# A change to a kernel

A Trainium2 kernel in raw Bass. Each change is traced through the code before it is run; then its result is given, and at the end why.

## The inputs

From the reference program:

~~~python
kernel_name = 'mk_vit_tower_cls_d2_tok_img1024_r4_af2195'
~~~

The reference program's inputs, by name, type and shape:

~~~text
x: float32 [32, 3, 96, 96]
cls_tok: float32 [1, 1, 256]
L0_tok_W: float32 [768, 256]
L0_tok_b: float32 [256]
L0_attn_Wq: float32 [256, 256]
L0_attn_bq: float32 [256]
L0_attn_Wk: float32 [256, 256]
L0_attn_bk: float32 [256]
L0_attn_Wv: float32 [256, 256]
L0_attn_bv: float32 [256]
L0_attn_dist_emb: float32 [511, 16]
L0_attn_Wo: float32 [256, 256]
L0_attn_bo: float32 [256]
L0_attn_ln_gamma: float32 [256]
L0_attn_ln_beta: float32 [256]
L0_ffn_ln1_g: float32 [256]
L0_ffn_ln1_b: float32 [256]
L0_ffn_ln2_g: float32 [256]
L0_ffn_ln2_b: float32 [256]
L0_ffn_Wq: float32 [256, 256]
L0_ffn_bq: float32 [256]
L0_ffn_Wk: float32 [256, 256]
L0_ffn_bk: float32 [256]
L0_ffn_Wv: float32 [256, 256]
L0_ffn_bv: float32 [256]
L0_ffn_Wo: float32 [256, 256]
L0_ffn_bo: float32 [256]
L0_ffn_Wr: float32 [256, 8]
L0_ffn_br: float32 [8]
L0_ffn_e_w1: float32 [8, 256, 1024]
L0_ffn_e_b1: float32 [8, 1024]
L0_ffn_e_w2: float32 [8, 1024, 256]
L0_ffn_e_b2: float32 [8, 256]
L1_attn_Wq: float32 [256, 256]
L1_attn_bq: float32 [256]
L1_attn_Wk: float32 [256, 256]
L1_attn_bk: float32 [256]
L1_attn_Wv: float32 [256, 256]
L1_attn_bv: float32 [256]
L1_attn_Wo: float32 [256, 256]
L1_attn_bo: float32 [256]
L1_attn_m: float32 [16]
L1_ffn_qw: float32 [256, 256]
L1_ffn_qb: float32 [256]
L1_ffn_kw: float32 [256, 64]
L1_ffn_kb: float32 [64]
L1_ffn_vw: float32 [256, 64]
L1_ffn_vb: float32 [64]
L1_ffn_ow: float32 [256, 256]
L1_ffn_ob: float32 [256]
L1_ffn_gate_w: float32 [256, 8]
L1_ffn_w1: float32 [8, 256, 512]
L1_ffn_w2: float32 [8, 512, 256]
L1_ffn_norm1_w: float32 [256]
L1_ffn_norm2_w: float32 [256]
~~~

## The kernel

This version passes the check below. Parts that the changes do not touch are left out, as marked.

~~~python
from contextlib import ExitStack
import numpy as np
import concourse.bass as bass
from concourse import mybir
F32 = mybir.dt.float32
I32, U32 = mybir.dt.int32, mybir.dt.uint32
ALU = mybir.AluOpType
ACT = mybir.ActivationFunctionType
AX = mybir.AxisListType
IMAGES, PER = 32, 3
GROUPS = -(-IMAGES // PER)
PATCH, SIDE = 16, 6
SEQ = SIDE * SIDE + 1
TOK = PER * SEQ
PAD = -(-TOK // 16) * 16
COL = 64
# ... lines 17 to 19 left out
E, HEADS, HD = 256, 16, 16
CT = E // 128
# ... lines 22 to 28 left out
REL_CUTS = (0, 37, 73)
HPC = 3
CHUNKS = -(-HEADS // HPC)
EXPERTS = 8
F0, F1 = 1024, 512
CAPACITY = int(1.25 * IMAGES * SEQ * 2 / EXPERTS)
LAST_REAL = (IMAGES - (GROUPS - 1) * PER) * SEQ
# ... lines 36 to 45 stand in the diff
MASKED = -1e30
ROWS = ["a_bo", "a_g", "a_b", "f_bo", "l_bq", "l_bk", "l_bv", "l_bo", "g_ob", "g_n1", "g_n2"]
COLS = ["a_bq", "a_bk", "a_bv", "f_g1", "f_b1", "f_g2", "f_b2", "f_bq", "f_bk", "f_bv",
# ... lines 49 to 51 left out
def build_tower(nc, A):
    ctx = ExitStack()
    with ctx:
        def sb(name, shape, dtype=F32):
            return ctx.enter_context(nc.sbuf_tensor("sb_" + name, shape, dtype))
        def sem(name):
            return ctx.enter_context(nc.semaphore(name))
        banks8 = ctx.enter_context(nc.psum_tensor("banks", [128, 8, 512], F32))
        bank = [banks8[:, i, :] for i in range(8)]
        ident = sb("ident", [128, 128])
# ... lines 62 to 69 left out
        before_all = sb("before", [PAD, TOK])
        before = before_all[0:TOK, :]
# ... lines 72 to 77 left out
        slot_base_all = sb("slot_base", [PAD, 2, EXPERTS])
        slot_base = slot_base_all[0:TOK]
        real_all = sb("real", [PAD, 1])
# ... lines 81 to 94 left out
        b_up = [sb(f"b_up{i}", [128, F0 // 128]) for i in range(BUFS)]
        b_dn = [sb(f"b_dn{i}", [TILE, E]) for i in range(BUFS)]
# ... lines 97 to 99 left out
        def col(name, c):
            return cols[:, COLS.index(name), c:c + 1]
        def mat(name, c, lo=0, hi=E):
# ... lines 103 to 125 left out
        order = sb("order", [TOK, GROUPS, EXPERTS])
# ... lines 127 to 134 stand in the diff
        x_T = sb("x_T", [128, CT, CHUNK])
# ... lines 136 to 147 stand in the diff
            return t[:, bass.ds(g * width, width)]
# ... lines 149 to 229 left out
        s_rows = sem("s_rows")
        s_idle = sem("s_idle")
        s_init = sem("s_init")
        s_weights = [sem(f"s_weights{i}") for i in range(BUFS)]
# ... lines 234 to 241 stand in the diff
                     XS=XS_dram[i])
            for n in ("listed", "links", "plan", "up", "act",
                      "x_rows", "xT_psum", "x_T", "down", "y", "stored", "back", "added"):
# ... lines 245 to 247 left out
        m0, m1 = mixture(0, F0), mixture(1, F1)
# ... lines 249 to 254 left out
        RING = 4
        s_fin_stat = sem("s_fin_stat")
        s_fin_rstd = sem("s_fin_rstd")
# ... lines 258 to 264 stand in the diff
        A_MATS, F_MATS = 4, 8
        rows_in = A["rows"].rearrange("r e -> (r e)").partition_broadcast(128)
        embed_loads = [(wtok[:], A["wtok"])]
        rel_loads = [(ident[:], A["c_ident"]), (base_all[:], A["base"]), (cols[:], A["cols"]),
                     (mats[:, 0:A_MATS], A["mats"][:, 0:A_MATS]), (relq[:], A["relq"]), (relk[:], A["relk"]),
                     (head_of_row[:], A["c_head_of_row"]), (third_of_head_all[:], A["c_third"]),
                     (rows_all[:].rearrange("p r e -> p (r e)"), rows_in)]
        causal_loads = [(mats[:, A_MATS:F_MATS], A["mats"][:, A_MATS:F_MATS]), (causal_all[:], A["c_causal"]),
# ... lines 273 to 279 stand in the diff
        def idle_element():
            carriers[0] += 1
            return idle[0:1, carriers[0] - 1:carriers[0]]
        def carry_dve():
            nc.vector.memset(idle_element(), 0.0)
        def carry_pool():
            nc.gpsimd.tensor_tensor(idle_element(), half[0:1, :], half[0:1, :], ALU.add)
        def carry_pe(free):
# ... lines 288 to 315 stand in the diff
                eng.dma_start(dst, src[bass.ds(e, 1)].rearrange("o p n -> p (o n)")).then_inc(done, 16)
            if M is m0:
                eng.dma_start(b_up[b][:], A["eb1"][bass.ds(e, 1)].rearrange("o p n -> p (o n)")).then_inc(done, 16)
                eng.dma_start(b_dn[b][:], A["eb2"][bass.ds(e, 1)].rearrange("o n -> (o n)").partition_broadcast(TILE))\
                    .then_inc(done, 16)
        @block.sync
        def _(sp):
            def load(pairs, done):
                for dst, src in pairs:
                    sp.dma_start(dst, src).then_inc(done, 16)
            def send_relative(n):
# ... lines 327 to 330 left out
                for i, way in enumerate(("q", "k")):
                    sp.wait_ge(s_qe_out[i], 16 * (n + 1))
                    src = rel_scratch[way]
# ... lines 334 to 347 left out
            def relative_block(n, last=False):
                if not last:
                    sp.wait_ge(s_tok, n + 1)
                    at = bass.ds(n + 1, 1)
                    sp.dma_start(patches_flat, A["xT"][at].rearrange("o p k t -> p (o k t)")).then_inc(s_patch, 16)
                send_relative(n)
            sp.dma_start(patches_flat, A["xT"][0].rearrange("p k t -> p (k t)")).then_inc(s_patch, 16)
# ... lines 355 to 359 left out
            load_expert(sp, m0, 0, 0, s_weights[0])
            load_expert(sp, m0, 1, 1, s_weights[1])
# ... lines 362 to 404 stand in the diff
                    sp.dma_start(A["out"][top:end, lo * E:hi * E], H[top:end, lo * E:hi * E]).then_inc(s_out, 16)
            sp.wait_ge(s_out, 16 * 2 * len(SPANS))
        @block.tensor
        def _(pe):
# ... lines 409 to 588 left out
            output(a2, m, "f")
# ... lines 590 to 648 stand in the diff
                pe.wait_ge(ln["s_xin"], n + 1)
# ... lines 650 to 652 left out
                last.then_inc(ln["s_xT_psum"], 1)
# ... lines 654 to 734 left out
            pe.wait_ge(m1["s_position"], GROUPS + n)
# ... lines 736 to 742 stand in the diff
                act.wait_ge(L["s_xT_psum"], L["at"] + n + 1)
                nc.scalar.activation(L["xT"][:].rearrange("p c t -> p (c t)"), L["in_psum"], ACT.Copy)\
                    .then_inc(L["s_xT"], 1)
            def copy_three(L, n):
                nc.scalar.activation(
                    L["x3"].rearrange("p c j (r k) -> p (c j) r k", r=HPC),
                    L["in_psum"].rearrange("p (cj k) -> p cj k", k=SEQ)[:, :, None, :]
                    .to_broadcast([128, CT * PER, HPC, SEQ]), ACT.Copy).then_inc(L["s_x3"], 1)
            def copy_scaled(L, n, p):
                act.wait_ge(L["s_xT_psum"], L["at"] + n + 1)
                src = L["in_psum"]
                for c in range(CT):
                    last = nc.scalar.activation(L["xT"][:, c, :], src[:, c * TOK:(c + 1) * TOK], ACT.Identity,
                                                bias=col(p + "_b1", c), scale=col(p + "_g1", c))
                last.then_inc(L["s_xT"], 1)
                for c in range(CT):
                    last = nc.scalar.activation(
# ... lines 760 to 762 left out
                        bias=col(p + "_b1", c), scale=col(p + "_g1", c))
# ... lines 764 to 811 left out
            def distances(n):
                for i in range(2):
                    for part in range(2):
                        u = 2 * i + part
                        lo, hi = REL_CUTS[part], REL_CUTS[part + 1]
# ... lines 817 to 822 left out
            def normed_T(n):
                act.wait_ge(s_nT_psum, n + 1)
                for c in range(CT):
                    last = nc.scalar.activation(nT[:, c, :], a2["b"][0][:, c * TOK:(c + 1) * TOK], ACT.Identity,
                                                bias=col("f_b2", c), scale=col("f_g2", c))
                last.then_inc(s_nT, 1)
                act.wait_ge(a2["s_in2"], n + 1)
                act.dma_start(X_dram[bass.ds(n * PAD, PAD)], a2["work2_pad"][:]).then_inc(s_rows, 16)
# ... lines 831 to 842 stand in the diff
                act.wait_ge(M["s_listed"], 32 * n)
                nc.scalar.activation(rows_out[0:TOK, :], L["work2"][:], ACT.Copy).then_inc(s_copied, 1)
            def first_layer(n, causal=True, last=False, routed=True):
                m = n - 1
                queries_keys(a1, n, "a_bq", "a_bk")
                distances(n)
                spread_queries(a1, n)
                if causal:
                    copy_scaled(a2, m, "f")
                    if routed:
                        gate_exps(m - 1)
                    queries_keys(a2, m, "f_bq", "f_bk")
                    if routed:
                        rows_copied(m0, a2, m - 1)
                    exps(a2, m)
                    probs_T(a2, m)
                exps(a1, n)
                if causal:
                    ctx_out(a2, m)
                    ctx_T(a2, m, "f_bv")
                probs_T(a1, n)
                ctx_out(a1, n)
                if not last:
                    copy_in(a1, n + 1)
                ctx_T(a1, n, "a_bv")
                if not last:
                    copy_three(a1, n + 1)
                if causal:
                    normed_T(m)
            act.wait_ge(s_const, 16 * N_CONST)
            act.wait_ge(s_zeroed, 1)
            act.wait_ge(s_padded, 1)
# ... lines 875 to 886 stand in the diff
# ... lines 887 to 892 left out
# ... lines 893 to 917 stand in the diff
            nc.scalar.activation(inv_scale[:, 1, :], inv_scale[:, 0, :], ACT.Exp, scale=-float(np.log(SEQ)))\
                .then_inc(s_scale, 1)
            def cos_1(n):
                act.wait_ge(ln["s_xT_psum"], n + 1)
# ... lines 922 to 979 left out
# ... lines 980 to 986 stand in the diff
# ... lines 987 to 1032 left out
            def shift(L, n, extra):
# ... lines 1034 to 1037 left out
                if extra == "rel":
                    ins = nc.vector.tensor_tensor(o, s, relb[:, 0, :].rearrange("p (k g h) -> p g k h", g=HALVES, h=HC),
                                                  ALU.add)
                elif extra == "causal":
                    ins = nc.vector.tensor_tensor(o, s, causal[:, None, :, None].to_broadcast(
# ... lines 1043 to 1218 left out
            def first_layer(n, causal=True, last=False, routed=True):
                m = n - 1
                if causal:
                    causal_pre(m, routed)
                keys(a1, n)
                values(a1, n)
                if causal:
                    keys(a2, m)
                    values(a2, m)
                    shift(a2, m, "causal")
                    normalise(a2, m)
                dve.wait_ge(s_relsum, n + 1)
                shift(a1, n, "rel")
                if not last:
                    rel_embed(n + 1, n)
                normalise(a1, n)
                if not last:
                    rel_norm(n + 1)
                if causal:
                    causal_post(m)
                    causal_norm(m)
                    if routed:
                        positions(m0, m - 1)
                        gates0(m - 1)
                rel_post(n)
                if not last:
                    assert link_no["rel"] == DVE_LINKS["rel"] + 2
                    link_no["rel"] = 2
# ... lines 1247 to 1256 left out
            def mlink(ins):
                moe_links[0] += 1
                ins.then_inc(s_links, 1)
                dve.wait_ge(s_links, moe_links[0])
            def entries(link_, k):
# ... lines 1262 to 1267 left out
                link_(nc.vector.tensor_reduce(tie_of[:], order_pos[:], AX.X, ALU.add))
# ... lines 1269 to 1282 stand in the diff
                def tie_link(ins):
                    links[0] += 1
# ... lines 1285 to 1291 stand in the diff
                                                         of_chosen[:, :, e - 1:e], ALU.add))
                    for k in range(2, EXPERTS):
                        entries(tie_link, k)
# ... lines 1295 to 1301 stand in the diff
                            h = H[:, g * E:(g + 1) * E]
                            dve.wait_ge(s_tie_listed, 16 * (TIE_LISTED + at + 1))
# ... lines 1304 to 1316 left out
            causal_norm(m)
# ... lines 1318 to 1364 stand in the diff
            def cos_pre(n):
                carry_dve()
# ... lines 1367 to 1451 left out
            gqa_normed(m)
# ... lines 1453 to 1459 stand in the diff
                dve.wait_ge(s_both[k][i], 16 * (hi - lo))
                for g in range(lo, hi):
# ... lines 1462 to 1465 left out
            def last_statistics(i):
                lo, hi = SPANS[i]
# ... lines 1468 to 1476 left out
            def last_rows(i):
                lo, hi = SPANS[i]
# ... lines 1479 to 1493 left out
        def _(pool):
# ... lines 1495 to 1533 left out
            def wait_alone():
                pool.sem_inc(s_idle, 1)
            def place_rows(M, n):
# ... lines 1537 to 1539 left out
                for k in range(2):
                    pool.indirect_dma_start(
                        out=M["XS"], out_offset=bass.IndirectOffsetOnAxis(ap=slot_now[:, k:k + 1], axis=0),
# ... lines 1543 to 1582 stand in the diff
                            pool.wait_ge(s_tie_links, TIE_LINKS + at)
                            gather(y_back[0][:], m0, slot[:, g * EXPERTS + k:g * EXPERTS + k + 1], s_tie_listed)
                    pool.wait_ge(s_tie_links, TIE_LINKS + TIE_ROWS)
                pool.nop()
            def get_back(n, first=False):
# ... lines 1588 to 1590 left out
                nc.gpsimd.tensor_copy(slot_get[:], slot[:, bass.ds(n * EXPERTS, 2)]).then_inc(s_slot_get, 1)
# ... lines 1592 to 1603 left out
            def first_layer(n, causal=True, last=False, routed=True):
                m = n - 1
                if causal:
                    causal_rstd(m)
                rel_biases(n)
                if causal:
                    causal_bias(m)
                rel_sum(n)
                if not last:
                    rel_rstd(n + 1, n)
                if causal:
                    causal_rstd2(m)
                rel_rstd2(n)
                if causal:
                    end_links(a2)
                if causal and routed:
                    place_rows(m0, m - 1)
                if not last:
                    assert link_no["rel"] == POOL_LINKS["rel"] + 1
                    link_no["rel"] = 1
            rel_rstd(0)
# ... lines 1625 to 1631 stand in the diff
            causal_rstd(m)
            causal_bias(m)
            place_rows(m0, m - 1)
            causal_rstd2(m)
# ... lines 1636 to 1642 stand in the diff
                pool.wait_ge(ln["s_stat"], n + 1)
# ... lines 1644 to 1665 left out
            def second_layer(n, gqa=True, last=False, routed=True):
# ... lines 1667 to 1677 left out
                if gqa:
                    gqa_rstd2(m)
                    assert link_no["gqa"] == POOL_LINKS["gqa"] + 1
                    link_no["gqa"] = 1
# ... lines 1682 to 1688 stand in the diff
            m = GROUPS - 1
# ... lines 1690 to 1704 left out
            def last_scales(k):
                lo, hi = SPANS[k]
# ... lines 1707 to 1722 left out
def _layout(i):
# ... lines 1724 to 1759 left out
    last = emb.shape[0] // 2
# ... lines 1761 to 1780 left out
    a["c_before"] = (t[:, None] < t[:TOK]).astype(f)
    expert = np.arange(EXPERTS)
# ... lines 1783 to 1788 stand in the diff
def kernel(**inputs):
# ... lines 1790 to 1793 left out
    A = {n: nc.dram_tensor("in_" + n, v.shape, mybir.dt.from_np(v.dtype), kind="ExternalInput").ap()
         for n, v in arrays.items()}
    A["out"] = nc.dram_tensor("out", (TOK, GROUPS * E), F32, kind="ExternalOutput").ap()
# ... lines 1797 to 1800 left out
~~~

## The check

Each version is built for the chip and then run in the instruction-level simulator with its race detector on. The run must end, and the outputs must be finite and agree with the reference within bounds. A version can fail by a data race, a semaphore race, a deadlock, NaN or inf, wrong values, a read of memory that it has not written, or a refusal by the build. The simulator fills memory that was never written with NaN and refuses most reads of bytes that still belong to an earlier tile.

## Change 1, to the kernel above

~~~diff
--- before.py
+++ after.py
@@ -36,10 +36,11 @@
 TILE = 128
 PARTS = 3
 CHUNK = PARTS * TILE
-CHUNKS_OF = (-(-IMAGES * SEQ // CHUNK), -(-CAPACITY // CHUNK))
+TILES0 = -(-IMAGES * SEQ // TILE)
 BUFS = 2
-SLOTS = tuple(n * CHUNK for n in CHUNKS_OF)
-EXTRA = CHUNKS_OF[0] - 1
+SLOTS = ((TILES0 + 1) * TILE, CHUNK)
+assert CAPACITY <= CHUNK
+EMPTY = ((0, 4), (4, 10), (10, 16), (16, 22))
 SPANS = ((0, 4), (4, 8), (8, 11))
 FAR = 2 ** 20
 EPS, EPS_A, EPS_R = 1e-5, 1e-12, 1e-6
@@ -127,8 +128,12 @@
         order_pos = sb("order_pos", [TOK, GROUPS, EXPERTS])
         picked = sb("picked", [TOK, GROUPS, EXPERTS])
         tie_of = sb("tie_of", [TOK, GROUPS])
-        rare_f = sb("rare_f", [1, 2])
-        rare_flag = sb("rare", [1, 1], I32)
+        plan_f = sb("plan_f", [1, 2, EXPERTS + 1])
+        plan = sb("plan", [1, 2, EXPERTS + 1], I32)
+        ties_f = sb("ties_f", [1, 1])
+        ties = sb("ties", [1, 1], I32)
+        over = sb("over", [1, EXPERTS, TILES0 - 1])
+        fulls = sb("fulls", [1, TILES0 - 1])
         x_rows = sb("x_rows", [TILE, PARTS, E])
         y_rows = sb("y_rows", [TILE, PARTS, E])
         y_back = [sb(f"y_back{i}", [PAD, E]) for i in range(2)]
@@ -136,12 +141,13 @@
         w_up = [sb(f"w_up{i}", [128, CT * F0]) for i in range(2)]
         w_dn = [sb(f"w_dn{i}", [128, F0 // 128 * E]) for i in range(2)]
         mid_flat = sb("mid", [128, 2 * REL * HEADS + 2 * HS])
-        mid = mid_flat[:, 0:F0 // 128 * CHUNK].rearrange("p (f t) -> p f t", t=CHUNK)
+        mids = [mid_flat[:, 0:w // 128 * n].rearrange("p (f t) -> p f t", t=n) for w, n in ((F0, TILE), (F1, CHUNK))]
         spare_halves = [w[0:PAD, F1 * CT + i * E:F1 * CT + (i + 1) * E] for w in (*w_up, *w_dn) for i in range(4)]
         spare_mid = [mid_flat[0:PAD, F1 // 128 * CHUNK + i * E:F1 // 128 * CHUNK + (i + 1) * E] for i in range(6)]
         y_both = (spare_halves[0:GROUPS], (spare_halves + spare_mid)[GROUPS:2 * GROUPS])
         X_dram = nc.dram_tensor("X_dram", [GROUPS * PAD, E], F32, kind="Internal").ap()
         XS_dram = [nc.dram_tensor(f"XS_dram{i}", [EXPERTS * SLOTS[i], E], F32, kind="Internal").ap() for i in range(2)]
+        SPARE_dram = nc.dram_tensor("SPARE_dram", [TILE, E], F32, kind="Internal").ap()
         rel_scratch = {n: nc.dram_tensor("scratch_" + n, [PAD, REL * HEADS], F32, kind="Internal").ap()
                        for n in ("q", "k")}
         def of_group(t, g, width=E):
@@ -234,8 +240,7 @@
         s_tie_links = sem("s_tie_links")
         s_tie_listed = sem("s_tie_listed")
         TIE_ROWS = (EXPERTS - 2) * GROUPS
-        PER_GROUP = EXPERTS + 1
-        TIE_LISTED = 1 + PER_GROUP * GROUPS
+        TIE_LISTED = (EXPERTS - 1) * GROUPS
         TIE_LINKS = EXPERTS + 6 * (EXPERTS - 2)
         def mixture(i, width):
             M = dict(i=i, at=GROUPS * i, tag=f"moe{i}", width=width, nf=width // 128, slots=SLOTS[i],
@@ -258,7 +263,6 @@
         s_fin_rows = sem("s_fin_rows")
         s_fin = sem("s_fin")
         s_out = sem("s_out")
-        s_spare_weights = sem("s_spare_weights")
         s_both = [[sem(f"s_both{k}{i}") for i in range(len(SPANS))] for k in range(2)]
         fin = dict(st=sb("fin_st", [TOK, GROUPS, 6]), mv=sb("fin_mv", [TOK, GROUPS, 2]),
                               va=sb("fin_va", [TOK, GROUPS]), rs=sb("fin_rs", [TOK, GROUPS]))
@@ -273,7 +277,7 @@
                         (wr0[:], A["wr0"]), (br0_all[:], A["br0"].partition_broadcast(128))]
         late_loads = [(mats[:, F_MATS:], A["mats"][:, F_MATS:]), (of_image_all[:], A["c_of_image"]),
                       (same_head[:], A["c_same_head"]), (before_all[:], A["c_before"]), (rev8_all[:], A["c_rev8"]),
-                      (slot_base_all[:], A["c_slot_base"]), (real_all[:], A["c_real"]),
+                      (slot_base_all[:], A["c_slot_base"]), (real_all[:], A["c_real"]), (fulls[:], A["c_fulls"]),
                       (wr1[:], A["wr1"])]
         N_CONST, N_REST = len(rel_loads), len(causal_loads) + len(late_loads)
         carriers = [0]
@@ -288,28 +292,49 @@
             nc.tensor.matmul(free[0:1, 0:1], ident[:, 0:1], ident[:, 0:1], start=True, stop=True)
         def rel_banks(u):
             return 2 * (u % 2)
-        def rare(eng):
-            return eng.value_load(rare_flag[0:1, 0:1], min_val=0, max_val=EXPERTS * IMAGES * SEQ)
-        def spare_chunks(eng, start, chunk):
-            with eng.If(rare(eng) > 0):
-                with eng.Fori(0, EXPERTS) as e:
-                    start(e)
-                    for t in range(EXTRA):
-                        chunk(e, t, EXPERTS + EXTRA * e + t)
-                    eng.nop()
-            eng.nop()
-        def rows_of(M, at):
-            return M["XS"][at].rearrange("(p t) d -> p t d", t=PARTS)
-        def chunk_rows(M, e, t=0):
-            at = e * M["slots"] + t * CHUNK
-            if isinstance(at, int):
-                return rows_of(M, slice(at, at + CHUNK))
-            return rows_of(M, bass.ds(nc.s_assert_within(at, 0, EXPERTS * M["slots"] - CHUNK), CHUNK))
+        def tied(eng):
+            return eng.value_load(ties[0:1, 0:1], min_val=0, max_val=EXPERTS * IMAGES * SEQ)
+        def tiles_in_all(eng):
+            return eng.value_load(plan[0:1, 1, EXPERTS:EXPERTS + 1], min_val=EXPERTS, max_val=TILES0 * EXPERTS)
+        def is_first(t):
+            return isinstance(t, int) and t == 0
+        def walk(eng, tile, unroll=False):
+            def expert(i, b):
+                e = BUFS * i + b
+                n = eng.value_load(plan[0:1, 0, bass.ds(e, 1)], min_val=1, max_val=TILES0)
+                at = eng.value_load(plan[0:1, 1, bass.ds(e, 1)], min_val=0, max_val=TILES0 * EXPERTS)
+                tile(i, b, e, 0, at)
+                if unroll:
+                    with eng.If(n > 1):
+                        tile(i, b, e, 1, at + 1)
+                        with eng.If(n > 2):
+                            tile(i, b, e, 2, at + 2)
+                            with eng.If(n > 3):
+                                with eng.Fori(3, TILES0) as t:
+                                    with eng.If(n > t):
+                                        tile(i, b, e, t, at + t)
+                                    eng.nop()
+                            eng.nop()
+                        eng.nop()
+                else:
+                    with eng.Fori(1, TILES0) as t:
+                        with eng.If(n > t):
+                            tile(i, b, e, t, at + t)
+                        eng.nop()
+            with eng.Fori(0, EXPERTS // BUFS) as i:
+                for b in range(BUFS):
+                    expert(i, b)
+                eng.nop()
+        def tile_rows(e, t):
+            at = nc.s_assert_within(e * SLOTS[0] + t * TILE, 0, EXPERTS * SLOTS[0] - TILE)
+            return XS_dram[0][bass.ds(at, TILE)]
+        def chunk_rows(e):
+            return XS_dram[1][e * CHUNK:(e + 1) * CHUNK].rearrange("(p t) d -> p t d", t=PARTS)
         block = ctx.enter_context(nc.Block())
         LOADS = (4, 2)
-        def weights_there(M, e):
+        def weights_there(M, i):
             before_ = 0 if M is m0 else LOADS[0] * EXPERTS // BUFS
-            return 16 * (before_ + LOADS[M["i"]] * (e // BUFS + 1))
+            return 16 * (before_ + LOADS[M["i"]] * (i + 1))
         def load_expert(eng, M, e, b, done):
             up, down = (A["e_w1"], A["e_w2"]) if M is m0 else (A["g_w1"], A["g_w2"])
             for dst, src in ((w_up[b][:, 0:CT * M["width"]], up), (w_dn[b][:, 0:M["nf"] * E], down)):
@@ -362,43 +387,47 @@
             with sp.Fori(1, GROUPS - 1) as n:
                 relative_block(n)
             relative_block(GROUPS - 1, last=True)
-            def rows_in(M, e):
-                sp.dma_start(x_rows[:], chunk_rows(M, e)).then_inc(M["s_x_rows"], 16)
-            def token_rows(M):
-                if M is m0:
-                    sp.wait_ge(M["s_plan"], 1)
-                    with sp.If(rare(sp) > 0):
-                        sp.wait_ge(s_tie_listed, 16 * TIE_LISTED)
-                    sp.nop()
+            def rows_placed(M):
                 sp.wait_ge(M["s_listed"], 16 * 2 * GROUPS)
-                rows_in(M, 0)
+            def walked_rows():
+                def next_weights(e, b, u):
+                    sp.wait_ge(m0["s_y"], u + 1)
+                    load_expert(sp, m0, nc.s_assert_within(e + 1, 2, EXPERTS - 1), 1 - b, s_weights[1 - b])
+                def tile(i, b, e, t, u):
+                    sp.wait_ge(m0["s_xT_psum"], u + 1)
+                    sp.dma_start(x_rows[:, 0, :], tile_rows(e, t)).then_inc(m0["s_x_rows"], 16)
+                    if is_first(t):
+                        with sp.If(i > 0) if b == 0 else sp.If(i < EXPERTS // BUFS - 1):
+                            next_weights(e, b, u)
+                        sp.nop()
+                sp.wait_ge(m0["s_plan"], 1)
+                with sp.If(tied(sp) > 0):
+                    sp.wait_ge(s_tie_listed, 16 * TIE_LISTED)
+                sp.nop()
+                rows_placed(m0)
+                walk(sp, tile)
+                u = tiles_in_all(sp)
+                sp.wait_ge(m0["s_xT_psum"], u + 1)
+                sp.dma_start(x_rows[:, 0, :], XS_dram[0][0:TILE]).then_inc(m0["s_x_rows"], 16)
+                sp.wait_ge(m0["s_y"], u + 1)
+            def chunked_rows():
+                def rows_in(e):
+                    sp.dma_start(x_rows[:], chunk_rows(e)).then_inc(m1["s_x_rows"], 16)
+                rows_placed(m1)
+                rows_in(0)
                 for e in range(EXPERTS):
                     if e + 1 < EXPERTS:
-                        sp.wait_ge(M["s_xT_psum"], e + 1)
-                        rows_in(M, e + 1)
-                    sp.wait_ge(M["s_y"], 2 * (e + 1))
-                    sp.dma_start(chunk_rows(M, e), y_rows[:]).then_inc(M["s_stored"], 16)
+                        sp.wait_ge(m1["s_xT_psum"], e + 1)
+                        rows_in(e + 1)
+                    sp.wait_ge(m1["s_y"], 2 * (e + 1))
+                    sp.dma_start(chunk_rows(e), y_rows[:]).then_inc(m1["s_stored"], 16)
                     if e + BUFS < EXPERTS:
-                        load_expert(sp, M, e + BUFS, e % BUFS, s_weights[e % BUFS])
-                sp.wait_ge(M["s_stored"], 16 * EXPERTS)
-            def spare_start(e):
-                sp.wait_ge(m0["s_y"], 2 * (EXTRA * e + EXPERTS))
-                sp.sem_inc(s_idle, 1)
-                load_expert(sp, m0, e, 0, s_spare_weights)
-            def spare_rows(e, t, u):
-                sp.wait_ge(m0["s_xT_psum"], u)
-                sp.sem_inc(s_idle, 1)
-                sp.dma_start(x_rows[:], chunk_rows(m0, e, t + 1)).then_inc(m0["s_x_rows"], 16)
-                sp.wait_ge(m0["s_y"], 2 * u + 2)
-                sp.sem_inc(s_idle, 1)
-                sp.dma_start(chunk_rows(m0, e, t + 1), y_rows[:]).then_inc(m0["s_stored"], 16)
-                sp.wait_ge(m0["s_stored"], 16 * u + 16)
-                sp.sem_inc(s_idle, 1)
-            token_rows(m0)
-            spare_chunks(sp, spare_start, spare_rows)
+                        load_expert(sp, m1, e + BUFS, e % BUFS, s_weights[e % BUFS])
+                sp.wait_ge(m1["s_stored"], 16 * EXPERTS)
+            walked_rows()
             load_expert(sp, m1, 0, 0, s_weights[0])
             load_expert(sp, m1, 1, 1, s_weights[1])
-            token_rows(m1)
+            chunked_rows()
             for lo, hi in SPANS:
                 sp.wait_ge(s_fin, hi)
                 for top, end in ((0, WHOLE), (WHOLE, TOK)):
@@ -590,59 +619,84 @@
             router_T(a2, bank[4], m, a2["s_in2"], a2["work2"], s_nT_psum)
             pe.wait_ge(m0["s_position"], m)
             router(logits0_psum, m, s_nT, nT, wr0, s_log)
-            def rows_T(M, u):
-                pe.wait_ge(M["s_x_rows"], 16 * u + 16)
-                for c in range(CT):
-                    for t in range(PARTS):
-                        last = nc.tensor.transpose(bank[4 + c][:, t * TILE:(t + 1) * TILE],
-                                                   x_rows[:, t, c * 128:(c + 1) * 128], ident[:, :])
-                last.then_inc(M["s_xT_psum"], 1)
-            def ups(M, b, u, first=False):
-                nf, width = M["nf"], M["width"]
-                pe.wait_ge(M["s_x_T"], u + 1)
-                for f in range(nf):
-                    if not (first and f < RING):
-                        pe.wait_ge(M["s_act"], u * nf + f + 1 - RING)
+            def walked():
+                M, nf, width, mid = m0, m0["nf"], m0["width"], mids[0]
+                def rows_T():
                     for c in range(CT):
-                        at = c * width + f * 128
-                        last = nc.tensor.matmul(bank[f % RING][:, 0:CHUNK], w_up[b][:, at:at + 128], x_T[:, c, :],
-                                                start=(c == 0), stop=(c == CT - 1))
-                    last.then_inc(M["s_up"], 1)
-            def downs(M, b, u, t):
-                nf = M["nf"]
-                for f in range(nf):
-                    if t == 0:
-                        pe.wait_ge(M["s_act"], u * nf + f + 1)
-                    last = nc.tensor.matmul(bank[6 + t // 2][:, t % 2 * E:(t % 2 + 1) * E],
-                                            mid[:, f, t * TILE:(t + 1) * TILE], w_dn[b][:, f * E:(f + 1) * E],
+                        last = nc.tensor.transpose(bank[4][:, c * TILE:(c + 1) * TILE], x_rows[:, 0, c * 128:(c + 1) * 128],
+                                                   ident[:, :])
+                    last.then_inc(M["s_xT_psum"], 1)
+                def down(b, u, f):
+                    pe.wait_ge(M["s_act"], RING + u * nf + f + 1)
+                    return nc.tensor.matmul(bank[5][:, 0:E], mid[:, f, :], w_dn[b][:, f * E:(f + 1) * E],
                                             start=(f == 0), stop=(f == nf - 1))
-                if t > 0:
-                    last.then_inc(M["s_down"], 1)
-            def experts(M):
-                rows_T(M, 0)
+                def tile(i, b, e, t, u):
+                    if is_first(t):
+                        pe.wait_ge(s_weights[b], weights_there(M, i))
+                    pe.wait_ge(M["s_x_T"], u + 1)
+                    for f in range(nf):
+                        pe.wait_ge(M["s_act"], RING + u * nf + f - 3)
+                        for c in range(CT):
+                            at = c * width + f * 128
+                            last = nc.tensor.matmul(bank[f % RING][:, 0:TILE], w_up[b][:, at:at + 128], x_T[:, c, 0:TILE],
+                                                    start=(c == 0), stop=(c == CT - 1))
+                        last.then_inc(M["s_up"], 1)
+                        if f == 2:
+                            pe.wait_ge(M["s_y"], u + 1)
+                        if f >= 2:
+                            down(b, u, f - 2)
+                    pe.wait_ge(M["s_x_rows"], 16 * (u + 2))
+                    carry_pe(bank[4])
+                    rows_T()
+                    down(b, u, nf - 2)
+                    down(b, u, nf - 1).then_inc(M["s_down"], 1)
+                pe.sem_inc(M["s_xT_psum"], 1)
+                pe.wait_ge(M["s_x_rows"], 16)
+                rows_T()
+                walk(pe, tile, unroll=True)
+            def chunked():
+                M, nf, width, mid = m1, m1["nf"], m1["width"], mids[1]
+                def rows_T(u):
+                    pe.wait_ge(M["s_x_rows"], 16 * u + 16)
+                    for c in range(CT):
+                        for t in range(PARTS):
+                            last = nc.tensor.transpose(bank[4 + c][:, t * TILE:(t + 1) * TILE],
+                                                       x_rows[:, t, c * 128:(c + 1) * 128], ident[:, :])
+                    last.then_inc(M["s_xT_psum"], 1)
+                def ups(b, u):
+                    pe.wait_ge(M["s_x_T"], u + 1)
+                    for f in range(nf):
+                        if u * nf + f >= RING:
+                            pe.wait_ge(M["s_act"], u * nf + f + 1 - RING)
+                        for c in range(CT):
+                            at = c * width + f * 128
+                            last = nc.tensor.matmul(bank[f % RING][:, 0:CHUNK], w_up[b][:, at:at + 128], x_T[:, c, :],
+                                                    start=(c == 0), stop=(c == CT - 1))
+                        last.then_inc(M["s_up"], 1)
+                def downs(b, u, t):
+                    for f in range(nf):
+                        if t == 0:
+                            pe.wait_ge(M["s_act"], u * nf + f + 1)
+                        last = nc.tensor.matmul(bank[6 + t // 2][:, t % 2 * E:(t % 2 + 1) * E],
+                                                mid[:, f, t * TILE:(t + 1) * TILE], w_dn[b][:, f * E:(f + 1) * E],
+                                                start=(f == 0), stop=(f == nf - 1))
+                    if t > 0:
+                        last.then_inc(M["s_down"], 1)
+                rows_T(0)
                 for e in range(EXPERTS):
                     b = e % BUFS
-                    pe.wait_ge(s_weights[b], weights_there(M, e))
-                    ups(M, b, e, first=e == 0)
+                    pe.wait_ge(s_weights[b], weights_there(M, e // BUFS))
+                    ups(b, e)
                     if e:
                         pe.wait_ge(M["s_y"], 2 * e)
-                    downs(M, b, e, 0)
-                    downs(M, b, e, 1)
+                    downs(b, e, 0)
+                    downs(b, e, 1)
                     if e + 1 < EXPERTS:
-                        rows_T(M, e + 1)
-                    downs(M, b, e, 2)
-            def spare_start(e):
-                pe.wait_ge(s_spare_weights, 16 * LOADS[0] * (e + 1))
-            def spare_chunk(e, t, u):
-                rows_T(m0, u)
-                ups(m0, 0, u)
-                pe.wait_ge(m0["s_y"], 2 * u)
-                for t_ in range(PARTS):
-                    downs(m0, 0, u, t_)
+                        rows_T(e + 1)
+                    downs(b, e, 2)
             rank(m0, GROUPS - 1, count=True)
             pe.wait_ge(m0["s_plan"], 1)
-            experts(m0)
-            spare_chunks(pe, spare_start, spare_chunk)
+            walked()
             def cos_block_1(n, first=False):
                 if not first:
                     pe.wait_ge(ln["s_done"], n)
@@ -736,7 +790,7 @@
             output(a3, n, "g")
             gqa_router(n)
             rank(m1, n)
-            experts(m1)
+            chunked()
         @block.scalar
         def _(act):
             def copy_in(L, n):
@@ -831,12 +885,20 @@
             def gate_exps(n):
                 act.wait_ge(s_shifted0, n + 1)
                 nc.scalar.activation(exped[:], shifted[:], ACT.Exp).then_inc(m0["s_exp"], 1)
-            def empty_slots(M):
+            def empty_chunks():
                 size = TILE // 2 * E
                 spare = A["c_spare"]
                 act.dma_start(
-                    M["XS"].rearrange("(e n p) d -> e n (p d)", e=EXPERTS, p=TILE // 2)[:, 0:2 * PARTS],
-                    bass.AP(tensor=spare.tensor, offset=spare.offset, ap=[[0, EXPERTS], [0, 2 * PARTS], [1, size]]))\
+                    XS_dram[1].rearrange("(n p) d -> n (p d)", p=TILE // 2),
+                    bass.AP(tensor=spare.tensor, offset=spare.offset, ap=[[0, EXPERTS * CHUNK // (TILE // 2)], [1, size]]))\
+                    .then_inc(s_init, 16)
+            def empty_slots(k):
+                size = TILE // 2 * E
+                spare = A["c_spare"]
+                lo, hi = EMPTY[k]
+                act.dma_start(
+                    XS_dram[0].rearrange("(e n p) d -> e n (p d)", e=EXPERTS, p=TILE // 2)[:, lo:hi],
+                    bass.AP(tensor=spare.tensor, offset=spare.offset, ap=[[0, EXPERTS], [0, hi - lo], [1, size]]))\
                     .then_inc(s_init, 16)
             def rows_copied(M, L, n):
                 act.wait_ge(L["s_in2"], L["at"] + n + 1)
@@ -875,12 +937,14 @@
             copy_in(a1, 0)
             copy_three(a1, 0)
             first_layer(0, causal=False)
-            empty_slots(m0)
-            first_layer(1, routed=False)
-            with act.Fori(2, GROUPS - 1) as n:
+            empty_slots(0)
+            for n in range(1, len(EMPTY)):
+                first_layer(n, routed=n > 1)
+                empty_slots(n)
+            with act.Fori(len(EMPTY), GROUPS - 1) as n:
                 first_layer(n)
             first_layer(GROUPS - 1, last=True)
-            empty_slots(m1)
+            empty_chunks()
             m = GROUPS - 1
             copy_scaled(a2, m, "f")
             gate_exps(m - 1)
@@ -893,25 +957,25 @@
             normed_T(m)
             rows_copied(m0, a2, m)
             gate_exps(m)
-            def gelu(M, b, u, bias):
-                nf = M["nf"]
-                for f in range(nf):
-                    act.wait_ge(M["s_up"], u * nf + f + 1)
-                    kw = dict(bias=b_up[b][:, f:f + 1]) if bias else {}
-                    nc.scalar.activation(mid[:, f, :], bank[f % RING][:, 0:CHUNK], ACT.Gelu, **kw)\
-                        .then_inc(M["s_act"], 1)
-            def gelus(M, bias):
+            def walked():
+                M, nf = m0, m0["nf"]
+                act.sem_inc(M["s_act"], RING)
+                def tile(i, b, e, t, u):
+                    if is_first(t):
+                        act.wait_ge(s_weights[b], weights_there(M, i))
+                    for f in range(nf):
+                        act.wait_ge(M["s_up"], u * nf + f + 1)
+                        nc.scalar.activation(mids[0][:, f, :], bank[f % RING][:, 0:TILE], ACT.Gelu, bias=b_up[b][:, f:f + 1])\
+                            .then_inc(M["s_act"], 1)
+                walk(act, tile, unroll=True)
+            def chunked():
+                M, nf = m1, m1["nf"]
                 for e in range(EXPERTS):
-                    if bias:
-                        act.wait_ge(s_weights[e % BUFS], weights_there(M, e))
-                    gelu(M, e % BUFS, e, bias)
-            def spare_start(e):
-                act.wait_ge(s_spare_weights, 16 * LOADS[0] * (e + 1))
-            def spare_chunk(e, t, u):
-                gelu(m0, 0, u, True)
-            gelus(m0, True)
-            act.wait_ge(m0["s_plan"], 1)
-            spare_chunks(act, spare_start, spare_chunk)
+                    for f in range(nf):
+                        act.wait_ge(M["s_up"], e * nf + f + 1)
+                        nc.scalar.activation(mids[1][:, f, :], bank[f % RING][:, 0:CHUNK], ACT.Gelu)\
+                            .then_inc(M["s_act"], 1)
+            walked()
             nc.scalar.activation(inv_scale[:, 0, :], cols[:, COLS.index("l_m"), :], ACT.Sigmoid)\
                 .then_inc(s_scale, 1)
             act.wait_ge(s_scale, 1)
@@ -980,7 +1044,7 @@
             ctx_T(a3, m, "g_vb")
             src_T(m)
             sigmoid_exps(m)
-            gelus(m1, False)
+            chunked()
         @block.vector
         def _(dve):
             link_no = {}
@@ -1269,14 +1333,21 @@
                 link_(nc.vector.tensor_scalar(slot_k, tie_of[:], float(FAR), None, ALU.add))
                 link_(nc.vector.tensor_tensor(order_pos[:], picked[:], of(2), ALU.mult))
                 link_(nc.vector.tensor_reduce(gate_k, order_pos[:], AX.X, ALU.add))
-            def plan_rare():
+            def plan_tiles():
+                whole = TILES0 - 1
                 count = count_psum[0:1, :]
-                most, all_ = rare_f[:, 0:1], rare_f[:, 1:2]
-                mlink(nc.vector.tensor_reduce(most, count, AX.X, ALU.max))
-                mlink(nc.vector.tensor_reduce(all_, count, AX.X, ALU.add))
-                mlink(nc.vector.tensor_scalar(most, most, -float(CHUNK), 0.0, ALU.add, ALU.max))
-                mlink(nc.vector.tensor_scalar(all_, all_, -2.0 * IMAGES * SEQ, None, ALU.add))
-                nc.vector.tensor_tensor(rare_flag[:], most, all_, ALU.max).then_inc(m0["s_plan"], 1)
+                tiles, at = (plan_f[0:1, j, :] for j in range(2))
+                mlink(nc.vector.tensor_tensor(over[:], count[:, :, None].to_broadcast([1, EXPERTS, whole]),
+                                              fulls[:, None, 0:whole].to_broadcast([1, EXPERTS, whole]), ALU.is_gt))
+                mlink(nc.vector.tensor_reduce(tiles[:, 0:EXPERTS], over[:], AX.X, ALU.add))
+                mlink(nc.vector.tensor_scalar(tiles[:, 0:EXPERTS], tiles[:, 0:EXPERTS], 1.0, None, ALU.add))
+                mlink(nc.vector.memset(tiles[:, EXPERTS:EXPERTS + 1], 0.0))
+                mlink(nc.vector.memset(at[:, 0:1], 0.0))
+                mlink(nc.vector.tensor_reduce(ties_f[:], count, AX.X, ALU.add))
+                mlink(nc.vector.tensor_scalar(ties[:], ties_f[:], -2.0 * IMAGES * SEQ, None, ALU.add))
+                for e in range(EXPERTS):
+                    mlink(nc.vector.tensor_tensor(at[:, e + 1:e + 2], at[:, e:e + 1], tiles[:, e:e + 1], ALU.add))
+                nc.vector.tensor_copy(plan[:], plan_f[:]).then_inc(m0["s_plan"], 1)
                 dve.wait_ge(m0["s_plan"], 1)
             def tie_entries():
                 links = [0]
@@ -1285,7 +1356,7 @@
                     ins.then_inc(s_tie_links, 1)
                     dve.wait_ge(s_tie_links, links[0])
                 of_chosen = routes[:].rearrange("p (g i e) -> p i g e", g=GROUPS, i=3)[:, 0]
-                with dve.If(rare(dve) > 0):
+                with dve.If(tied(dve) > 0):
                     tie_link(nc.vector.memset(order[:, :, 0:1], 0.0))
                     for e in range(1, EXPERTS):
                         tie_link(nc.vector.tensor_tensor(order[:, :, e:e + 1], order[:, :, e - 1:e],
@@ -1295,7 +1366,7 @@
                     assert links[0] == TIE_LINKS
                 dve.nop()
             def tie_rows():
-                with dve.If(rare(dve) > 0):
+                with dve.If(tied(dve) > 0):
                     for k in range(2, EXPERTS):
                         for g in range(GROUPS):
                             at = (k - 2) * GROUPS + g
@@ -1318,47 +1389,47 @@
             choose0(m, last=True)
             positions(m0, m)
             gates0(m)
-            plan_rare()
+            plan_tiles()
             tie_entries()
-            def rows_in(M, u, bias):
-                dve.wait_ge(M["s_xT_psum"], u + 1)
-                carry_dve()
-                if bias:
+            def walked():
+                M = m0
+                def rows_in():
+                    src = bank[4][:, 0:CT * TILE]
                     for c in range(CT):
-                        last = nc.vector.tensor_scalar(x_T[:, c, :], bank[4 + c][:, 0:CHUNK], col("f_g2", c),
+                        last = nc.vector.tensor_scalar(x_T[:, c, 0:TILE], src[:, c * TILE:(c + 1) * TILE], col("f_g2", c),
                                                        col("f_b2", c), ALU.mult, ALU.add)
-                else:
-                    last = nc.vector.tensor_copy(x_T[:], banks8[:, 4:4 + CT, 0:CHUNK])
-                last.then_inc(M["s_x_T"], 1)
-            def rows_done(M, b, u, bias):
-                for i, (lo, hi) in enumerate(((0, 2), (2, 3))):
-                    dve.wait_ge(M["s_down"], 2 * u + i + 1)
+                    last.then_inc(M["s_x_T"], 1)
+                def tile(i, b, e, t, u):
+                    if is_first(t):
+                        dve.wait_ge(s_weights[b], weights_there(M, i))
+                        carry_dve()
+                    dve.wait_ge(M["s_xT_psum"], u + 3)
                     carry_dve()
-                    src = bank[6 + i][:, 0:(hi - lo) * E].rearrange("p (t d) -> p t d", d=E)
-                    if bias:
-                        last = nc.vector.tensor_tensor(y_rows[:, lo:hi, :], src,
-                                                       b_dn[b][:, None, :].to_broadcast([TILE, hi - lo, E]), ALU.add)
-                    else:
-                        last = nc.vector.tensor_copy(y_rows[:, lo:hi, :], src)
-                    last.then_inc(M["s_y"], 1)
-            def weigh(M, bias):
-                rows_in(M, 0, bias)
+                    rows_in()
+                    dve.wait_ge(M["s_stored"], 16 * (u + 1))
+                    carry_dve()
+                    dve.wait_ge(M["s_down"], u + 1)
+                    nc.vector.tensor_tensor(y_rows[:, 0, :], bank[5][:, 0:E], b_dn[b][:], ALU.add).then_inc(M["s_y"], 1)
+                dve.sem_inc(M["s_y"], 1)
+                dve.wait_ge(M["s_xT_psum"], 2)
+                rows_in()
+                walk(dve, tile)
+            def chunked():
+                M = m1
+                def rows_in(u):
+                    dve.wait_ge(M["s_xT_psum"], u + 1)
+                    nc.vector.tensor_copy(x_T[:], banks8[:, 4:4 + CT, 0:CHUNK]).then_inc(M["s_x_T"], 1)
+                rows_in(0)
                 for e in range(EXPERTS):
                     if e + 1 < EXPERTS:
-                        rows_in(M, e + 1, bias)
-                    if bias:
-                        dve.wait_ge(s_weights[e % BUFS], weights_there(M, e))
+                        rows_in(e + 1)
                     if e:
                         dve.wait_ge(M["s_stored"], 16 * e)
-                    rows_done(M, e % BUFS, e, bias)
-            def spare_start(e):
-                dve.wait_ge(s_spare_weights, 16 * LOADS[0] * (e + 1))
-            def spare_chunk(e, t, u):
-                rows_in(m0, u, True)
-                dve.wait_ge(m0["s_stored"], 16 * u)
-                rows_done(m0, 0, u, True)
-            weigh(m0, True)
-            spare_chunks(dve, spare_start, spare_chunk)
+                    for i, (lo, hi) in enumerate(((0, 2), (2, 3))):
+                        dve.wait_ge(M["s_down"], 2 * e + i + 1)
+                        src = bank[6 + i][:, 0:(hi - lo) * E].rearrange("p (t d) -> p t d", d=E)
+                        nc.vector.tensor_copy(y_rows[:, lo:hi, :], src).then_inc(M["s_y"], 1)
+            walked()
             tie_rows()
             mlink(nc.vector.memset(prefix[:], 0.0))
             add_back(m0, 0, H[:, 0:E])
@@ -1453,7 +1524,7 @@
             logits_in(m)
             choose1(m, last=True)
             gates1(m)
-            weigh(m1, False)
+            chunked()
             dve.wait_ge(s_copied, 2 * GROUPS)
             def last_added(k, i):
                 lo, hi = SPANS[i]
@@ -1543,40 +1614,40 @@
                         in_=rows_out[:], in_offset=None, bounds_check=EXPERTS * M["slots"] - 1,
                         oob_is_err=False).then_inc(M["s_listed"], 16)
             def tie_rows():
-                size = TILE // 2 * E
-                spare = A["c_spare"]
-                with pool.If(rare(pool) > 0):
+                with pool.If(tied(pool) > 0):
                     pool.wait_ge(s_tie_links, TIE_LINKS)
                     pool.wait_ge(s_rows, 16 * GROUPS)
-                    pool.wait_ge(m0["s_listed"], 32 * GROUPS)
-                    pool.dma_start(
-                        m0["XS"].rearrange("(e n p) d -> e n (p d)", e=EXPERTS, p=TILE // 2)[:, 2 * PARTS:],
-                        bass.AP(tensor=spare.tensor, offset=spare.offset,
-                                ap=[[0, EXPERTS], [0, 2 * PARTS * EXTRA], [1, size]])).then_inc(s_tie_listed, 16)
                     for g in range(GROUPS):
-                        done = 16 * (1 + PER_GROUP * g)
-                        pool.wait_ge(s_tie_listed, done)
+                        done = 16 * (EXPERTS - 1) * g
+                        if g:
+                            pool.wait_ge(s_tie_listed, done)
                         pool.dma_start(y_back[0][:], X_dram[g * PAD:(g + 1) * PAD]).then_inc(s_tie_listed, 16)
                         pool.wait_ge(s_tie_listed, done + 16)
-                        for k in range(EXPERTS):
+                        for k in range(2, EXPERTS):
                             pool.indirect_dma_start(
                                 out=m0["XS"],
                                 out_offset=bass.IndirectOffsetOnAxis(ap=slot[:, g * EXPERTS + k:g * EXPERTS + k + 1], axis=0),
                                 in_=y_back[0][:], in_offset=None, bounds_check=EXPERTS * m0["slots"] - 1,
                                 oob_is_err=False).then_inc(s_tie_listed, 16)
                 pool.nop()
-            def stored(M):
-                pool.wait_ge(M["s_stored"], 16 * EXPERTS)
-                if M is m0:
-                    with pool.If(rare(pool) > 0):
-                        pool.wait_ge(M["s_stored"], 16 * (EXPERTS + EXTRA * EXPERTS))
-                    pool.nop()
+            def walked():
+                def tile(i, b, e, t, u):
+                    at = tile_rows(e, t)
+                    pool.wait_ge(m0["s_y"], u + 2)
+                    wait_alone()
+                    pool.dma_start(at, y_rows[:, 0, :]).then_inc(m0["s_stored"], 16)
+                pool.dma_start(SPARE_dram, A["c_spare"]).then_inc(m0["s_stored"], 16)
+                pool.wait_ge(m0["s_plan"], 1)
+                walk(pool, tile)
+                u = tiles_in_all(pool)
+                pool.wait_ge(m0["s_stored"], 16 * (u + 1))
+                wait_alone()
             def gather(out, M, at, done):
                 pool.indirect_dma_start(out=out, out_offset=None, in_=M["XS"],
                                         in_offset=bass.IndirectOffsetOnAxis(ap=at, axis=0),
                                         bounds_check=EXPERTS * M["slots"] - 1, oob_is_err=False).then_inc(done, 16)
             def tie_back():
-                with pool.If(rare(pool) > 0):
+                with pool.If(tied(pool) > 0):
                     for k in range(2, EXPERTS):
                         for g in range(GROUPS):
                             at = (k - 2) * GROUPS + g
@@ -1625,7 +1696,10 @@
             first_layer(0, causal=False)
             first_layer(1, routed=False)
             pool.wait_ge(s_init, 16)
-            with pool.Fori(2, GROUPS - 1) as n:
+            for n in range(2, len(EMPTY)):
+                first_layer(n)
+            pool.wait_ge(s_init, 16 * len(EMPTY))
+            with pool.Fori(len(EMPTY), GROUPS - 1) as n:
                 first_layer(n)
             first_layer(GROUPS - 1, last=True)
             m = GROUPS - 1
@@ -1636,7 +1710,7 @@
             place_rows(m0, m)
             pool.wait_ge(m0["s_plan"], 1)
             tie_rows()
-            stored(m0)
+            walked()
             tie_back()
             get_back(0, first=True)
             def cos_rstd(n):
@@ -1682,7 +1756,7 @@
             cos_rstd(0)
             second_layer(0, gqa=False)
             second_layer(1, routed=False)
-            pool.wait_ge(s_init, 32)
+            pool.wait_ge(s_init, 16 * (len(EMPTY) + 1))
             with pool.Fori(2, GROUPS - 1) as n:
                 second_layer(n)
             second_layer(GROUPS - 1, last=True)
@@ -1783,6 +1857,7 @@
     first_slot = np.stack([expert * n for n in SLOTS]).astype(f)
     a["c_slot_base"] = np.broadcast_to(first_slot - f(FAR), (PAD, 2, EXPERTS))
     a["c_real"] = (t[:, None] < LAST_REAL).astype(f)
+    a["c_fulls"] = (np.arange(1, TILES0) * TILE).astype(f)[None]
     a["c_spare"] = np.zeros((TILE, E), f)
     a["c_rev8"] = np.broadcast_to((EXPERTS - np.arange(EXPERTS)).astype(f), (PAD, EXPERTS))
     return {n: np.ascontiguousarray(v) for n, v in a.items()}
~~~

### Trace

1. Hunks in diff order.
   - Constants: TILES0 = ceil(1184/128) = 10. SLOTS = (1408, 384), EMPTY is in 64-row units, CAPACITY = 370 ≤ 384.
   - Buffers: `plan_f`, `plan`, `ties_f`, `ties`, `over` and `fulls` arrive. `mid` splits into `mids` (1024 and 1536 columns), and `SPARE_dram` arrives.
   - Semaphores: TIE_LISTED = 77, `s_spare_weights` goes.
   - Loads: `c_fulls` joins `late_loads`.
   - Helpers: `tied`, `tiles_in_all`, `walk`, `tile_rows`, `chunk_rows`; `weights_there` takes i.
   - SP: `walked_rows` and `chunked_rows`.
   - PE: `walked` on banks 0-5, `chunked` as before.
   - ACT: four `empty_slots(k)` plus `empty_chunks` on `s_init`; `walked` and `chunked` for gelu.
   - DVE: `plan_tiles`, `walked`, `chunked`.
   - Pool: `tie_rows` without the spare fill, `walked` does the stores, `s_init` waits are 16, 64 and 80.
   - Host: `c_fulls`.

2. Shapes. EMPTY covers units 0..22, and 22·64 = 1408 rows, the whole of an expert's slots. `over` is [1, 8, 9] and `fulls` is [1, 9], holding 128..1152, so an expert gets 1 to 10 tiles. `plan[0,1,e]` is the prefix sum and element 8 the total N, at least 8. `at[:, 0:1]` and `tiles[:, 8:9]` are memset, so all of `plan_f` is written before the copy to `plan`.

3. Do `x_rows` loads and transposes pair up? PE's `sem_inc` makes `s_xT_psum` 1. SP at u=0 waits 1 and loads; `s_x_rows` = 16; `rows_T` makes 2. At u=1 SP waits 2, after the transpose that read tile 0. PE in tile 0 waits 32, and its transpose makes 3. At the end SP waits N+1 and issues the dummy load; PE tile N-1 waits 16(N+1), and DVE waits N+2. Counts close.

4. Can `x_T` be overwritten while ups still read it? DVE in tile u waits `s_xT_psum >= u+3`, signalled by transposes behind all ups of tile u. The Trainium skill's TensorE page states that matmuls start and complete in program order. PE's `s_x_T >= u+1` also shows that DVE has finished bank 4 before `carry_pe(bank[4])`.

5. Ring of banks 0-3: `s_act` starts at 4. For u=0, f=4 the wait is 4+4-3 = 5, the first gelu. For u=1, f=0 it is 4+8-3 = 9, gelu number 5, the one that last read bank 0. `down` waits 4+8u+f+1, the matching gelu. Bank 5 is reused after `s_y >= u+1`, with DVE starting `s_y` at 1. These agree.

6. Stores: the SPARE copy makes `s_stored` 16. DVE in tile u waits 16(u+1); Pool waits `s_y >= u+2`, then stores. Only one store is in flight, so each threshold has one meaning. The dummy read of XS rows 0..127 follows through `s_xT_psum >= N+1`, which implies DVE finished tile N-3 and stores to N-4; with N ≥ 8 tile 0's store is among them.

7. Weights: at e=1 SP loads expert 2 into buffer 0 after `s_y >= u+1`, the last y of expert 0. e=6 loads 7, and e=7 loads nothing. Each load adds 64, and `weights_there` asks 64(i+1). The m1 base is 16·16 = 256, four loads per buffer. Consistent.

8. Pool's `s_init` wait of 16 now has a second DMA that may be in flight. ACT issues `empty_slots(1)` after its `first_layer(1)`, while Pool waits 16 after its own. Pool's `rel_rstd2(1)` and `end_links(a2)` lie between the work ACT needs and the wait, so the printed lines show no order of that wait before `empty_slots(1)`. Both fills issue from ACT and add to one semaphore; the skill's DMA page says two DMAs in flight sharing one semaphore can meet an early threshold with mixed increments, and completion is not FIFO per issuing engine. The first fill is a whole layer older, so in practice it will have landed. This is a weakness, detected or not by the checker's treatment of one queue. Coverage itself holds: groups 0 and 1 use at most 222 rows of an expert's first 256, and 64 is awaited before group 2.

9. Removed waits. ACT's old end was `gelus(m0, True)`, `act.wait_ge(m0["s_plan"], 1)`, `spare_chunks(...)`. The new end is `walked()` alone. Who waits for `s_plan` before reading `plan`? SP has `sp.wait_ge(m0["s_plan"], 1)`. PE has it before `walked()`. Pool has it in context and again in `walked`. DVE has it at the end of `plan_tiles`. On ACT there is none.

10. Does anything else order ACT? Its `walked` runs `act.sem_inc(M["s_act"], RING)`, then `walk`, whose `expert(0, 0)` at once executes `n = eng.value_load(plan[0:1, 0, bass.ds(e, 1)], min_val=1, max_val=TILES0)`. The waits on `s_weights` and `s_up` sit inside `tile`, after both loads. Before `walked`, `gate_exps(m)` waits only `s_shifted0`, and `rows_copied` waits `s_listed` of earlier groups. DVE needs that very exponent for `gates0(m)`, and only then runs `plan_tiles()`: seven linked instructions, eight prefix additions, then `nc.vector.tensor_copy(plan[:], plan_f[:])`. ACT therefore reaches the load well before DVE's write, with no edge between them. No left-out line lies between `gate_exps(m)` and the first load.

11. Consequence. ACT takes n and at for expert 0 from bytes DVE has yet to write. ACT then waits on `s_up` at a garbage count, and DVE's later write of `plan` conflicts with that unordered read. The same access is also a first read of unwritten bytes, so a stale-read report is the near alternative; values and termination would be wrong further on.

12. Remaining places. `tie_rows` gives 7 increments per group, 77 in all, equal to TIE_LISTED. `chunked` keeps the old m1 counts; its DVE part drops `carry_dve`, and its waits on `s_xT_psum` and `s_down` stay.

13. Weighing. The missing ACT wait is met on every schedule: a read of `plan` unordered with its only writer. The `s_init` sharing comes earlier in time but is only possible, and rests on how strictly one queue is treated. The forecast is a data race on `plan`, with an unwritten read as the second guess.

Verdict before the run: it fails with a data race (chance of passing: 6 in 100).

### Result

The version failed with a semaphore race.

~~~text
SemaphoreRace: Pool (I-5863) waits for semaphore $207 s_init >= 16, which can be met by Activation (I-2765) (incremented it to 16) and also by Activation (I-2823) (incremented it to 32): on hardware the wait may pass after either.
~~~

## Trying a fix

Step 8 found this: Pool's `s_init >= 16` should count I-2765, likely `empty_slots(0)`, yet I-2823, likely `empty_slots(1)`, is unordered with it and brings 32. The wait must precede `first_layer(1)`, whose scores Activation needs first. Steps 9 and 10's missing Activation wait on `s_plan` is restored too.

~~~diff
--- before.py
+++ after.py
@@ -961,4 +961,5 @@
                 M, nf = m0, m0["nf"]
                 act.sem_inc(M["s_act"], RING)
+                act.wait_ge(M["s_plan"], 1)
                 def tile(i, b, e, t, u):
                     if is_first(t):
@@ -1695,6 +1696,6 @@
             rel_rstd(0)
             first_layer(0, causal=False)
+            pool.wait_ge(s_init, 16)
             first_layer(1, routed=False)
-            pool.wait_ge(s_init, 16)
             for n in range(2, len(EMPTY)):
                 first_layer(n)
~~~

Activation's `exps(a1, 1)` likely depends on DVE's `shift`, which follows `s_relsum >= 2` from Pool's `rel_sum(1)`, so the fill that brings 32 comes after the moved wait. Activation's group 0 work should not need Pool's layer 1, though left-out lines could hide such a cycle. The `s_plan` wait orders the plan loads. No count changes. Overlapping fills and placements in `XS_dram[0]`, and the new dynamic walk, may still hide a fault. Chance of passing: 66 in 100.

The patched version failed with a data race.

~~~text
RaceCondition: Single-core race (core 0)
WRITE(sb_causal_work2) without proper synchronization with prior op READ(sb_causal_work2) that updates s_rows to 176, but this WRITE only waited on s_rows >= 160. The prior op is SDMA packets on HWDGE queue of Activation (qActDynamicHW) engines 0,1,2,3,4,5,6,7,8,9,10,11,12,13,14,15 (#15 on engine 0).
Prior Instruction I-3136 : ACT DMACopy wait:S[causal_in2]>=11 out=[dt.float32@X_dram_set+286720:[[256, 112], [1, 256]]] in=[dt.float32@sb_causal_work2_set:[[256, 112], [1, 256]]] queue=qActDynamicHW mode=Copy oob_is_err=True cce_op=AluOpType.bypass single_packet=False ant_dge_precooked=True  update:S[s_rows]+=16
[cut]
~~~

### A second try, on top of the first

The run gets past both first faults; this one they likely hid. I-3136 is `normed_T(10)`: it waits `s_in2 >= 11`, reads `sb_causal_work2` and brings `s_rows` to 16 × 11 = 176. The conflicting WRITE, seen only in the message's first line, had waited for 160; the rest is cut. It is likely a second-layer norm that reuses `work2`. The printed wait for 176 is Pool's, inside `tie_rows`. Change 1 narrowed that branch from `rare`, also true when an expert has more than 384 rows, to `tied`. Without ties nobody printed waits for 176. The repair needs an unconditional wait before `work2` is reused. DVE's `walked` suits: its first `x_T` gates PE's matmuls, then Activation's gelus and Pool's stores. No other printed DMA read lost its wait this way.

~~~diff
--- before.py
+++ after.py
@@ -1412,4 +1412,5 @@
                     dve.wait_ge(M["s_down"], u + 1)
                     nc.vector.tensor_tensor(y_rows[:, 0, :], bank[5][:, 0:E], b_dn[b][:], ALU.add).then_inc(M["s_y"], 1)
+                dve.wait_ge(s_rows, 16 * GROUPS)
                 dve.sem_inc(M["s_y"], 1)
                 dve.wait_ge(M["s_xT_psum"], 2)
~~~

DVE passes 176 before it makes any `x_T`, so every engine that follows the walk is ordered after the last read of `sb_causal_work2`. Activation issues all 11 row DMAs before its own walk, so no cycle arises, and no count changes. The wait stands just before a `sem_inc`, with no new carrier. The unseen writer may sit elsewhere, and the walk or second layer may hold a further fault. Chance of passing: 73 in 100.

The patched version passed the check.

The pass confirms the three added orders together (not run on a chip); neither the `plan` wait nor the writer of `work2` was tested alone, and the causes guess at left-out lines. The patch cures, with more order than needed: the first fill no longer overlaps Pool's `first_layer(1)`, and DVE's walk waits for row DMAs. If the unseen writer comes after DVE's `walked()`, the wait could likely stand there instead. "The wait must precede" is false: Activation could await 16 before `empty_slots(1)`.

## Why change 1 failed

Step 8 and the first try name the pair rightly. An increment that a wait does not count is safe when it is ordered after the wait, or after the increments that the wait counted; here it was ordered after neither. The Trainium skill's DMA page gives the ground: DMAs in flight that share a semaphore can fill a threshold with mixed engine completions, and completion is not FIFO per issuing engine. Before the change the two fills were separated by the whole first stage, with waits for 16 and 32.

The second fault has its own rule. A compute engine may rewrite a buffer that a DMA reads only when it is ordered after that read, as it is once ordered after that DMA's full count, and a wait inside a run-time branch gives this order only when the branch is taken. The old branch on `rare` likely was taken here, by an expert with more than 384 rows. That is inferred, since no counts are printed.

On a chip the mixing is possible in principle. The first fill is a whole layer older, so it has probably landed; actual harm is not run.

The trace in hindsight. Step 8 found the exact pair but called it "a weakness, detected or not by the checker's treatment of one queue". Step 13 then ranked it below `plan` as "only possible". A semaphore race is judged by what the waits order, not by likely timing, so an unordered second increment was already the failure, and it is reached layers before `walk`.

Steps 9 to 11 hold on the printed lines about the missing `s_plan` wait. No run reported that later fault, and both patched versions had the wait, so it stayed untested alone.

Step 12 closed `tie_rows` on counts alone. It did not ask what the waits inside the old `rare` branch ordered for code outside it. The first try's run then showed the DMA read of `work2` left unordered, and the patched version, with an unconditional wait for 176, passed.

To carry over. When one DMA fill is split into several that share a semaphore, check that each later fill is issued only after the earlier count has been reached or after every wait on a smaller count has passed; an older DMA on the same queue does not give that order. When a run-time branch is narrowed, check which later accesses relied on the waits inside it.
